# A change to a kernel

A Trainium2 kernel in raw Bass. Each change is traced through the code before it is run; then its result is given, and at the end why.

## The inputs

From the reference program:

~~~python
kernel_name = 'mk_conv_seq_d1_conv_nchw512_r4_563306'
_drawn_inputs = setup_inputs
def setup_inputs(seed: int=0):
    np.random.seed(seed)
    _w = jnp.asarray
    def _rec_inputs():
        import jax
        import jax.numpy as jnp
        _gk = jax.random.key(seed)
        x = -0.000125 + 0.9999 * jax.random.normal(jax.random.fold_in(_gk, 1), (16, 128, 16, 16), jnp.float32)
        return x
    x = _rec_inputs()
    def _L0_conv_setup():
        import jax, jax.numpy as jnp
        import numpy as np
        B, C, H, W, HEADS = (16, 128, 16, 16, 8)
        EPS = 1e-05
        key = jax.random.key(seed)
        ks = jax.random.split(key, 5)
        s = C ** (-0.5)
        return {'x': jax.random.normal(ks[0], (B, C, H, W), dtype=jnp.float32), 'Wq': jax.random.normal(ks[1], (C, C), dtype=jnp.float32) * s, 'Wk': jax.random.normal(ks[2], (C, C), dtype=jnp.float32) * s, 'Wv': jax.random.normal(ks[3], (C, C), dtype=jnp.float32) * s, 'Wo': jax.random.normal(ks[4], (C, C), dtype=jnp.float32) * s, 'gamma': jnp.ones((C,), dtype=jnp.float32), 'beta': jnp.zeros((C,), dtype=jnp.float32)}
    _L0_conv_all = _L0_conv_setup()
    _L0_conv_in = {k: v for k, v in _L0_conv_all.items() if k in ('Wq', 'Wk', 'Wv', 'Wo', 'gamma', 'beta')}
    del _L0_conv_all
    return {'x': x, 'L0_conv_Wq': _L0_conv_in['Wq'], 'L0_conv_Wk': _L0_conv_in['Wk'], 'L0_conv_Wv': _L0_conv_in['Wv'], 'L0_conv_Wo': _L0_conv_in['Wo'], 'L0_conv_gamma': _L0_conv_in['gamma'], 'L0_conv_beta': _L0_conv_in['beta']}
def setup_inputs(seed=0):
    import zlib
    import numpy as np
    out = dict(_drawn_inputs(seed))
    spreads = {'L0_conv_gamma': (1.0, 0.2), 'L0_conv_beta': (0.0, 0.1)}
    factors = {}
    for name, (base, spread) in spreads.items():
        noise = np.random.default_rng([zlib.crc32(name.encode()), seed]).standard_normal(out[name].shape)
        drawn = base * np.exp(spread * noise) if base else spread * noise
        out[name] = jnp.asarray(drawn.astype(out[name].dtype))
    for name, factor in factors.items():
        out[name] = (out[name] * factor).astype(out[name].dtype)
    return out
~~~

## The kernel

This version passes the check below. Lines that stand in the diff are not repeated here, as marked.

~~~python
from contextlib import ExitStack
import concourse.bass as bass
from concourse import mybir
ALU = mybir.AluOpType
ACT = mybir.ActivationFunctionType
AX = mybir.AxisListType
F32 = mybir.dt.float32
F32R = mybir.dt.float32r
BF16 = mybir.dt.bfloat16
B = 16
C = 128
N = 256
HEADS = 8
D = C // HEADS
# ... lines 15 to 42 stand in the diff
        wkv = w_sb[:, 0:2 * C]
        wq = w_sb[:, 2 * C:3 * C]
        woT = w_sb[:, 3 * C:4 * C]
# ... lines 46 to 67 stand in the diff
        rstd = sb("rstd", [C, 1])
# ... lines 69 to 85 stand in the diff
        w_lo_ready = sem("w_lo_ready")
        x_hi_ready = sem("x_hi_ready")
        x_lo_ready = sem("x_lo_ready")
        first_lo_ready = sem("first_lo_ready")
        kv_ready = sem("kv_ready")
        max_ready = sem("max_ready")
        shift_ready = sem("shift_ready")
        exp_ready = sem("exp_ready")
        sum_ready = sem("sum_ready")
        inv_ready = sem("inv_ready")
        probs_ready = sem("probs_ready")
        v_ready = sem("v_ready")
        ct_ready = sem("ct_ready")
        ct_masked = sem("ct_masked")
        u_ready = sem("u_ready")
        u_copied = sem("u_copied")
        a_ready = sem("a_ready")
        a_hi_ready = sem("a_hi_ready")
        a_lo_ready = sem("a_lo_ready")
        y_ready = sem("y_ready")
        y_copied = sem("y_copied")
        y_counted = sem("y_counted")
        aggregated = sem("aggregated")
        rstd_ready = sem("rstd_ready")
        mean_gamma_ready = sem("mean_gamma_ready")
        affine_ready = sem("affine_ready")
        std_ready = sem("std_ready")
# ... lines 113 to 171 stand in the diff
            blocks = same_head[:, :].rearrange("p (h d) -> p h d", d=D)
            nc.gpsimd.affine_select(out=blocks, in_=blocks, compare_op=ALU.is_ge, fill=0.0, base=0,
                                    pattern=[[-D, HEADS], [0, D]], channel_multiplier=1).then_inc(mask_step, 1)
            pool.wait_ge(mask_step, 3)
# ... lines 176 to 290 stand in the diff
                                    ALU.mult).then_inc(mean_gamma_ready, 1)
            dve.wait_ge(std_ready, 1)
            nc.vector.reciprocal(rstd[:, :], std[:, :]).then_inc(rstd_ready, 1)
            dve.wait_ge(rstd_ready, 1)
            nc.vector.tensor_tensor(scale[:, :], rstd[:, :], gamma_beta[:, 0:1], ALU.mult).then_inc(affine_ready, 1)
            dve.wait_ge(mean_gamma_ready, 1)
            nc.vector.scalar_tensor_tensor(out=shift[:, :], in0=mean_gamma[:, :], scalar=rstd[:, 0:1],
# ... lines 298 to 390 stand in the diff
    from concourse.bass_utils import run_bass_kernel_spmd
# ... lines 392 to 398 stand in the diff
    }
# ... lines 400 to 406 stand in the diff
~~~

## The check

Each version is built for the chip and then run in the instruction-level simulator with its race detector on. The run must end, and the outputs must be finite and agree with the reference within bounds. A version can fail by a data race, a semaphore race, a deadlock, NaN or inf, wrong values, a read of memory that it has not written, or a refusal by the build. The simulator fills memory that was never written with NaN and refuses most reads of bytes that still belong to an earlier tile.

## Change 1, to the kernel above

~~~diff
--- before.py
+++ after.py
@@ -15,28 +15,26 @@
 CH = N // 128
 T = 64
 PAIRS = B // 2
-PN = 2 * N
+GROUP = 4
 EPS = 1e-5
-EXTRA = 2
-LAST = PAIRS - 1
-IN_PSUM = PAIRS - 3
 LO_BY_VECTOR = 2
+IN_PSUM = 8
 WARM_UP = 7
+X_PIECES = [(0, 1), (1, 2), (2, 4), (4, 6), (6, 8), (8, 10), (10, 12), (12, 14), (14, 16)]
 STORES = [
-    (0, 1, [("vector", 0, 1)]),
-    (4, 6, [("vector", 4, 6)]),
-    (1, 2, [("vector", 1, 2)]),
-    (8, 12, [("vector", 8, 10), ("scalar", 10, 12)]),
-    (2, 4, [("vector", 2, 4)]),
-    (12, 16, [("vector", 12, 14), ("vector", 14, 16)]),
-    (6, 8, [("scalar", 6, 8)]),
+    (0, 2, "vector"),
+    (8, 10, "scalar"),
+    (2, 4, "vector"),
+    (4, 6, "vector"),
+    (10, 12, "scalar"),
+    (6, 8, "vector"),
+    (12, 14, "vector"),
+    (14, 16, "scalar"),
 ]
 def attention_batchnorm(nc: bass.Bass, x, w, affine, out):
     with ExitStack() as ctx:
         def sb(name, shape, dt=F32):
             return ctx.enter_context(nc.sbuf_tensor(name, shape, dt))
-        def ps(name, shape, dt=F32):
-            return ctx.enter_context(nc.psum_tensor(name, shape, dt))
         def sem(name):
             return ctx.enter_context(nc.semaphore(name))
         w_sb = sb("w_sb", [C, 4 * C])
@@ -46,22 +44,22 @@
         wkv_hi = sb("wkv_hi", [C, 2 * C], F32R)
         wkv_lo = sb("wkv_lo", [C, 2 * C], F32R)
         same_head = sb("same_head", [C, C])
-        identity = sb("identity", [C, 2, C], BF16)
+        identity = sb("identity", [C, GROUP, C], BF16)
         gamma_beta = sb("gamma_beta", [C, 2])
-        x_sb = sb("x_sb", [C, PAIRS, PN])
-        y_sb = sb("y_sb", [C, PAIRS, PN])
-        x_hi = sb("x_hi", [C, PAIRS, PN], F32R)
-        x_lo = sb("x_lo", [C, PAIRS, PN], F32R)
-        k_max = sb("k_max", [128, PAIRS, 2, CH * HEADS])
-        probs = sb("probs", [128, PAIRS, 2 * CH, C])
-        k_sum = sb("k_sum", [128, PAIRS, 2, CH * HEADS])
-        k_inv = sb("k_inv", [128, PAIRS, 2, CH * HEADS])
-        v_sb = sb("v_sb", [128, PAIRS, 2 * CH, C])
-        ct_sb = sb("ct_sb", [C, PAIRS, 2, C])
-        u_sb = sb("u_sb", [C, PAIRS, 2 * C])
-        a_hi = sb("a_hi", [C, PAIRS, 2 * C], F32R)
-        a_lo = sb("a_lo", [C, PAIRS, 2 * C], F32R)
-        stats = sb("stats", [C, (PAIRS + 1) * 6])
+        x_sb = sb("x_sb", [C, B, N])
+        y_sb = sb("y_sb", [C, B, N])
+        x_hi = sb("x_hi", [C, B, N], F32R)
+        x_lo = sb("x_lo", [C, B, N], F32R)
+        k_max = sb("k_max", [128, B, CH, HEADS])
+        probs = sb("probs", [128, B, CH, C])
+        k_sum = sb("k_sum", [128, B, CH * HEADS])
+        k_inv = sb("k_inv", [128, B, CH * HEADS])
+        v_sb = sb("v_sb", [128, B, CH, C])
+        ct_sb = sb("ct_sb", [C, B, C])
+        u_sb = sb("u_sb", [C, B, C])
+        a_hi = sb("a_hi", [C, B, C], F32R)
+        a_lo = sb("a_lo", [C, B, C], F32R)
+        stats = sb("stats", [C, PAIRS + 1, 6])
         mean_var = sb("mean_var", [C, 2])
         eps = sb("eps", [C, 1])
         std = sb("std", [C, 1])
@@ -69,17 +67,26 @@
         mean_gamma = sb("mean_gamma", [C, 1])
         scale = sb("scale", [C, 1])
         shift = sb("shift", [C, 1])
-        banks = ps("banks", [128, 8, 512])
-        def kv_bank(p):
-            return 6 if p == EXTRA else 2 * ((p - (p > EXTRA)) % 2)
-        def kv_before(p):
-            return max((q for q in range(p) if kv_bank(q) == kv_bank(p)), default=None)
-        def kv_ps(p):
-            return banks[:, kv_bank(p):kv_bank(p) + 2, :].rearrange("n i (g c) -> n (i g) c", g=CH)
+        banks = ctx.enter_context(nc.psum_tensor("banks", [128, 8, 512], F32))
+        def kv_bank(image):
+            return (4, 6, 0, 2, 0, 2, 0, 2)[image // 2] + image % 2
+        def kv_ps(lo, hi):
+            return banks[:, kv_bank(lo):kv_bank(lo) + hi - lo, :].rearrange("n i (g c) -> n i g c", g=CH)
+        def ct_ps(lo, hi):
+            return banks[:, 4, 0:(hi - lo) * T].rearrange("e (b d) -> e b d", d=T)
+        def u_ps(lo, hi):
+            return banks[:, 5, 0:(hi - lo) * C].rearrange("d (b o) -> d b o", o=C)
+        def a_ps(lo, hi):
+            return banks[:, 6, 0:(hi - lo) * C].rearrange("c (b o) -> c b o", o=C)
+        def y_ps(lo, hi):
+            if lo >= B - 2:
+                return banks[:, lo - B + 5:hi - B + 5, 0:N]
+            bank = 7 if lo < IN_PSUM else (lo - IN_PSUM) // 2
+            return banks[:, bank, lo % 2 * N:(lo % 2 + hi - lo) * N].rearrange("c (b n) -> c b n", n=N)
         wkv_landed = sem("wkv_landed")
         wqo_landed = sem("wqo_landed")
         affine_landed = sem("affine_landed")
-        x_landed = [sem(f"x_landed{i}") for i in range(6)]
+        x_landed = [sem(f"x_landed{i}") for i in range(len(X_PIECES))]
         mask_step = sem("mask_step")
         consts_ready = sem("consts_ready")
         w_hi_ready = sem("w_hi_ready")
@@ -113,59 +120,59 @@
         out_by_vector = sem("out_by_vector")
         out_by_scalar = sem("out_by_scalar")
         stored = sem("stored")
-        PIECES = [(0, 1), (1, 2), (2, 4), (4, 6), (6, 8), (8, 16)]
-        x_view = x_sb[:, :, :].rearrange("c p (b n) -> c (p b) n", n=N)
-        y_view = y_sb[:, :, :].rearrange("c p (b n) -> c (p b) n", n=N)
-        def parts(p, alone):
-            return [(0, 1), (1, 2)] if p in alone else [(0, 2)]
-        def run_slots(*stages):
-            for t in range(-8, PAIRS + 8):
-                for stage, back, alone, *some in stages:
-                    first, end = some or (0, PAIRS)
-                    if first <= t - back < end:
-                        for lo, hi in parts(t - back, alone):
-                            stage(t - back, lo, hi)
-        SOFTMAX = (0, 1, LAST)
-        CONTEXT = (LAST,)
-        def ct_ps(p, lo, hi):
-            return banks[:, 3 if (p, lo) == (LAST, 1) else 4, lo * T:hi * T]
-        def u_ps(p, lo, hi):
-            return banks[:, 1 if (p, lo) == (LAST, 1) else 5, lo * C:hi * C]
-        def a_ps(p, lo, hi):
-            return banks[:, 4 if (p, lo) == (LAST, 1) else 6, lo * C:hi * C]
-        def y_ps(p, lo, hi):
-            if p == LAST:
-                return banks[:, lo, 0:N]
-            return banks[:, 2 if p == IN_PSUM else 7, lo * N:hi * N]
-        def y_source(lo, hi):
-            if hi <= 2 * IN_PSUM:
-                return y_view[:, lo:hi, :]
-            if lo == 2 * LAST:
-                return banks[:, 0:2, 0:N]
-            return y_ps(lo // 2, 0, 2).rearrange("c (b n) -> c b n", n=N)
+        def in_memory(t, lo, hi):
+            if hi - lo == 1:
+                return t[lo // 2, :, lo % 2 * N:(lo % 2 + 1) * N]
+            return t[lo // 2:hi // 2].rearrange("p c n -> c p n")
+        def on_chip(t, lo, hi):
+            if hi - lo == 1:
+                return t[:, lo, :]
+            return t[:, lo:hi, :].rearrange("c (p i) n -> c p (i n)", i=2)
+        def outputs(maker, instruction, done):
+            for lo, hi, engine in STORES:
+                if engine == maker:
+                    source = y_sb[:, lo:hi, :] if lo < IN_PSUM else y_ps(lo, hi)
+                    instruction(y_sb[:, lo:hi, :], source).then_inc(done, 1)
         block = ctx.enter_context(nc.Block())
         @block.sync
         def _(sp):
-            for i, (lo, hi) in enumerate(PIECES):
-                sp.dma_start(x_view[:, lo:hi, :], x[lo:hi].rearrange("b c n -> c b n")).then_inc(x_landed[i], 16)
-                if i == 0:
-                    sp.dma_start(w_sb[:, 0:2 * C], w[:, 0:2 * C]).then_inc(wkv_landed, 16)
-                if i == 3:
-                    sp.dma_start(w_sb[:, 2 * C:4 * C], w[:, 2 * C:4 * C]).then_inc(wqo_landed, 16)
+            def load(i):
+                lo, hi = X_PIECES[i]
+                sp.dma_start(on_chip(x_sb, lo, hi), in_memory(x, lo, hi)).then_inc(x_landed[i], 16)
+            sp.dma_start(wkv, w[:, 0:2 * C]).then_inc(wkv_landed, 16)
+            load(0)
+            load(1)
+            load(2)
+            load(3)
+            load(4)
+            load(5)
+            sp.dma_start(w_sb[:, 2 * C:4 * C], w[:, 2 * C:4 * C]).then_inc(wqo_landed, 16)
+            load(6)
+            load(7)
+            load(8)
             sp.dma_start(gamma_beta[:, :], affine).then_inc(affine_landed, 16)
             vector_steps = scalar_steps = 0
-            for lo, hi, made_by in STORES:
-                for engine, _, _ in made_by:
-                    if engine == "vector":
-                        vector_steps += 1
-                        sp.wait_ge(out_by_vector, vector_steps)
-                    else:
-                        scalar_steps += 1
-                        sp.wait_ge(out_by_scalar, scalar_steps)
-                sp.dma_start(out[lo:hi].rearrange("b c n -> c b n"), y_view[:, lo:hi, :]).then_inc(stored, 16)
+            for lo, hi, maker in STORES:
+                if maker == "vector":
+                    vector_steps += 1
+                    sp.wait_ge(out_by_vector, vector_steps)
+                else:
+                    scalar_steps += 1
+                    sp.wait_ge(out_by_scalar, scalar_steps)
+                sp.dma_start(in_memory(out, lo, hi), on_chip(y_sb, lo, hi)).then_inc(stored, 16)
             sp.wait_ge(stored, 16 * len(STORES))
         @block.gpsimd
         def _(pool):
+            def split_lo(lo, hi):
+                pool.wait_ge(x_hi_ready, hi)
+                nc.gpsimd.tensor_tensor(x_lo[:, lo:hi, :], x_sb[:, lo:hi, :], x_hi[:, lo:hi, :].bitcast(F32),
+                                        ALU.subtract).then_inc(x_lo_ready, hi - lo)
+            def normalise(lo, hi):
+                pool.wait_ge(inv_ready, hi)
+                inv = k_inv[:, lo:hi, :].rearrange("n i (g o) -> n (i g) o", o=1)
+                heads = probs[:, lo:hi].rearrange("n i g (h d) -> n (i g h) d", d=D)
+                nc.gpsimd.tensor_tensor(heads, heads, inv.to_broadcast([128, (hi - lo) * CH * HEADS, D]),
+                                        ALU.mult).then_inc(probs_ready, hi - lo)
             nc.gpsimd.memset(same_head[:, :], 1.0).then_inc(mask_step, 1)
             nc.gpsimd.memset(identity[:, :, :], 0.0).then_inc(mask_step, 1)
             pool.wait_ge(mask_step, 2)
@@ -176,115 +183,201 @@
             nc.gpsimd.affine_select(out=blocks, in_=blocks, compare_op=ALU.is_ge, fill=0.0, base=D - 1,
                                     pattern=[[D, HEADS], [0, D]], channel_multiplier=-1).then_inc(consts_ready, 1)
             nc.gpsimd.affine_select(out=identity[:, :, :], in_=identity[:, :, :], compare_op=ALU.not_equal,
-                                    fill=1.0, base=0, pattern=[[0, 2], [-1, C]],
+                                    fill=1.0, base=0, pattern=[[0, GROUP], [-1, C]],
                                     channel_multiplier=1).then_inc(consts_ready, 1)
-            def split_lo(p, lo, hi):
-                px = slice(lo * N, hi * N)
-                pool.wait_ge(x_hi_ready, 2 * p + hi)
-                nc.gpsimd.tensor_tensor(x_lo[:, p, px], x_sb[:, p, px], x_hi[:, p, px].bitcast(F32),
-                                        ALU.subtract).then_inc(x_lo_ready, hi - lo)
-            def normalise(p, lo, hi):
-                pool.wait_ge(inv_ready, 2 * p + hi)
-                inv = k_inv[:, p, lo:hi, :].rearrange("n i (g o) -> n (i g) o", o=1)
-                heads = probs[:, p, CH * lo:CH * hi].rearrange("n g (h d) -> n (g h) d", d=D)
-                nc.gpsimd.tensor_tensor(heads, heads, inv.to_broadcast([128, (hi - lo) * CH * HEADS, D]),
-                                        ALU.mult).then_inc(probs_ready, hi - lo)
-            run_slots((normalise, -2, SOFTMAX), (split_lo, -6, SOFTMAX, LO_BY_VECTOR, PAIRS))
+            split_lo(2, 4)
+            split_lo(4, 6)
+            normalise(0, 2)
+            split_lo(6, 8)
+            split_lo(8, 10)
+            normalise(2, 4)
+            split_lo(10, 12)
+            normalise(4, 6)
+            split_lo(12, 14)
+            normalise(6, 8)
+            split_lo(14, 16)
+            normalise(8, 10)
+            normalise(10, 12)
+            normalise(12, 14)
+            normalise(14, 16)
         @block.scalar
         def _(act):
-            def split_hi(p, lo, hi):
-                for i, (first, end) in enumerate(PIECES):
-                    if 2 * p + lo <= first < 2 * p + hi:
-                        act.wait_ge(x_landed[i], 16)
-                px = slice(lo * N, hi * N)
-                nc.scalar.activation(x_hi[:, p, px], x_sb[:, p, px], ACT.Copy).then_inc(x_hi_ready, hi - lo)
-            def exponentials(p, lo, hi):
-                act.wait_ge(shift_ready, 2 * p + hi)
-                chunks = probs[:, p, CH * lo:CH * hi]
-                nc.scalar.activation(chunks, chunks, ACT.Exp).then_inc(exp_ready, hi - lo)
-            def copy_values(p, lo, hi):
-                act.wait_ge(shift_ready, 2 * p + hi)
-                chunks = slice(CH * lo, CH * hi)
-                nc.scalar.activation(v_sb[:, p, chunks], kv_ps(p)[:, chunks, C:2 * C],
+            def split_hi(lo, hi):
+                act.wait_ge(x_landed[X_PIECES.index((lo, hi))], 16)
+                nc.scalar.activation(x_hi[:, lo:hi, :], x_sb[:, lo:hi, :], ACT.Copy).then_inc(x_hi_ready, hi - lo)
+            def exponentials(lo, hi):
+                act.wait_ge(shift_ready, hi)
+                nc.scalar.activation(probs[:, lo:hi], probs[:, lo:hi], ACT.Exp).then_inc(exp_ready, hi - lo)
+            def copy_values(lo, hi):
+                act.wait_ge(shift_ready, hi)
+                nc.scalar.activation(v_sb[:, lo:hi], kv_ps(lo, hi)[:, :, :, C:2 * C],
                                      ACT.Copy).then_inc(v_ready, hi - lo)
-            def copy_u(p, lo, hi):
-                act.wait_ge(u_ready, 2 * p + hi)
-                nc.scalar.activation(u_sb[:, p, lo * C:hi * C], u_ps(p, lo, hi), ACT.Copy).then_inc(u_copied, hi - lo)
-            def split_a_hi(p, lo, hi):
-                act.wait_ge(a_ready, 2 * p + hi)
-                nc.scalar.activation(a_hi[:, p, lo * C:hi * C], a_ps(p, lo, hi), ACT.Copy
-                                     ).then_inc(a_hi_ready, hi - lo)
-            def copy_y(p, lo, hi):
-                act.wait_ge(y_ready, 2 * p + hi)
-                nc.scalar.activation(y_sb[:, p, :], y_ps(p, lo, hi), ACT.Copy).then_inc(y_copied, hi - lo)
-            run_slots((exponentials, 0, SOFTMAX), (copy_values, 0, SOFTMAX), (split_hi, -4, SOFTMAX),
-                      (split_a_hi, 3, CONTEXT), (copy_y, 4, CONTEXT, 0, IN_PSUM), (copy_u, 2, CONTEXT))
+            def copy_u(lo, hi):
+                act.wait_ge(u_ready, hi)
+                nc.scalar.activation(u_sb[:, lo:hi, :], u_ps(lo, hi), ACT.Copy).then_inc(u_copied, hi - lo)
+            def split_a_hi(lo, hi):
+                act.wait_ge(a_ready, hi)
+                nc.scalar.activation(a_hi[:, lo:hi, :], a_ps(lo, hi), ACT.Copy).then_inc(a_hi_ready, hi - lo)
+            def copy_y(lo, hi):
+                act.wait_ge(y_ready, hi)
+                nc.scalar.activation(y_sb[:, lo:hi, :], y_ps(lo, hi), ACT.Copy).then_inc(y_copied, hi - lo)
+            split_hi(0, 1)
+            split_hi(1, 2)
+            split_hi(2, 4)
+            exponentials(0, 1)
+            split_hi(4, 6)
+            exponentials(1, 2)
+            copy_values(0, 2)
+            split_hi(6, 8)
+            split_hi(8, 10)
+            exponentials(2, 4)
+            copy_values(2, 4)
+            exponentials(4, 6)
+            copy_values(4, 6)
+            split_hi(10, 12)
+            exponentials(6, 8)
+            copy_u(0, 2)
+            copy_values(6, 8)
+            split_a_hi(0, 2)
+            split_hi(12, 14)
+            exponentials(8, 10)
+            copy_u(2, 4)
+            copy_values(8, 10)
+            copy_y(0, 2)
+            split_a_hi(2, 4)
+            exponentials(10, 12)
+            copy_values(10, 12)
+            split_hi(14, 16)
+            copy_y(2, 4)
+            exponentials(12, 14)
+            copy_u(4, 8)
+            copy_values(12, 14)
+            split_a_hi(4, 8)
+            exponentials(14, 16)
+            copy_values(14, 16)
+            copy_y(4, 6)
+            copy_u(8, 12)
+            copy_y(6, 8)
+            split_a_hi(8, 12)
+            copy_u(12, 14)
+            split_a_hi(12, 14)
+            copy_u(14, 16)
+            split_a_hi(14, 16)
             act.wait_ge(aggregated, 1)
             nc.scalar.activation(std[:, :], mean_var[:, 1:2], ACT.Sqrt, bias=eps[:, 0:1]).then_inc(std_ready, 1)
             act.wait_ge(affine_ready, 2)
-            for engine, lo, hi in (step for _, _, made_by in STORES for step in made_by):
-                if engine == "scalar":
-                    nc.scalar.activation(y_view[:, lo:hi, :], y_source(lo, hi), ACT.Identity,
-                                         bias=shift[:, 0:1], scale=scale[:, 0:1]).then_inc(out_by_scalar, 1)
+            outputs("scalar", lambda to, of: nc.scalar.activation(to, of, ACT.Identity, bias=shift[:, 0:1],
+                                                                  scale=scale[:, 0:1]), out_by_scalar)
         @block.vector
         def _(dve):
+            def split_lo(lo, hi):
+                dve.wait_ge(x_hi_ready, hi)
+                nc.vector.tensor_tensor(x_lo[:, lo:hi, :], x_sb[:, lo:hi, :], x_hi[:, lo:hi, :].bitcast(F32),
+                                        ALU.subtract).then_inc(first_lo_ready, hi - lo)
+            def keys(lo, hi):
+                return kv_ps(lo, hi)[:, :, :, 0:C].rearrange("n i g (h d) -> n (i g) h d", d=D)
+            def largest_keys(lo, hi):
+                dve.wait_ge(kv_ready, hi)
+                nc.vector.tensor_reduce(k_max[:, lo:hi].rearrange("n i g h -> n (i g) h"), keys(lo, hi), AX.X,
+                                        ALU.max).then_inc(max_ready, hi - lo)
+            def shift_keys(lo, hi):
+                dve.wait_ge(max_ready, hi)
+                largest = k_max[:, lo:hi].rearrange("n i g (h o) -> n (i g) h o", o=1)
+                nc.vector.tensor_tensor(probs[:, lo:hi].rearrange("n i g (h d) -> n (i g) h d", d=D), keys(lo, hi),
+                                        largest.to_broadcast([128, (hi - lo) * CH, HEADS, D]),
+                                        ALU.subtract).then_inc(shift_ready, hi - lo)
+            def sum_heads(lo, hi):
+                dve.wait_ge(exp_ready, hi)
+                nc.vector.tensor_reduce(k_sum[:, lo:hi, :], probs[:, lo:hi].rearrange("n i g (h d) -> n (i g h) d", d=D),
+                                        AX.X, ALU.add).then_inc(sum_ready, hi - lo)
+            def invert_sums(lo, hi):
+                dve.wait_ge(sum_ready, hi)
+                nc.vector.reciprocal(k_inv[:, lo:hi, :], k_sum[:, lo:hi, :]).then_inc(inv_ready, hi - lo)
+            def mask_context(lo, hi):
+                dve.wait_ge(ct_ready, hi)
+                if lo == 0:
+                    dve.wait_ge(consts_ready, 2)
+                mask = same_head[:, :].rearrange("e (o t d) -> e o t d", o=1, t=2).to_broadcast([C, hi - lo, 2, T])
+                both = ct_ps(lo, hi).rearrange("e b (o d) -> e b o d", o=1).to_broadcast([C, hi - lo, 2, T])
+                nc.vector.tensor_tensor(ct_sb[:, lo:hi, :].rearrange("e b (t d) -> e b t d", t=2), both, mask,
+                                        ALU.mult).then_inc(ct_masked, hi - lo)
+            def split_a_lo(lo, hi):
+                dve.wait_ge(a_hi_ready, hi)
+                nc.vector.tensor_tensor(a_lo[:, lo:hi, :], a_ps(lo, hi), a_hi[:, lo:hi, :].bitcast(F32),
+                                        ALU.subtract).then_inc(a_lo_ready, hi - lo)
+            def count_y(lo, hi):
+                if lo < IN_PSUM:
+                    dve.wait_ge(y_copied, hi)
+                    y = y_sb[:, lo:hi, :]
+                else:
+                    dve.wait_ge(y_ready, hi)
+                    y = y_ps(lo, hi)
+                place = lo // 2 + (lo == B - 1)
+                nc.vector.bn_stats(stats[:, place, :], y.rearrange("c b n -> c (b n)")).then_inc(y_counted, 1)
             nc.vector.memset(eps[:, :], EPS)
             dve.wait_ge(wkv_landed, 16)
             nc.vector.tensor_copy(wkv_hi[:, :], wkv).then_inc(w_hi_ready, 1)
             dve.wait_ge(w_hi_ready, 1)
             nc.vector.tensor_tensor(wkv_lo[:, :], wkv, wkv_hi[:, :].bitcast(F32), ALU.subtract).then_inc(w_lo_ready, 1)
-            def split_lo(p, lo, hi):
-                dve.wait_ge(x_hi_ready, 2 * p + hi)
-                px = slice(lo * N, hi * N)
-                nc.vector.tensor_tensor(x_lo[:, p, px], x_sb[:, p, px], x_hi[:, p, px].bitcast(F32),
-                                        ALU.subtract).then_inc(first_lo_ready, hi - lo)
-            def keys(p, lo, hi):
-                return kv_ps(p)[:, CH * lo:CH * hi, 0:C].rearrange("n g (h d) -> n g h d", d=D)
-            def largest_keys(p, lo, hi):
-                dve.wait_ge(kv_ready, 2 * p + hi)
-                nc.vector.tensor_reduce(k_max[:, p, lo:hi, :], keys(p, lo, hi), AX.X, ALU.max
-                                        ).then_inc(max_ready, hi - lo)
-            def shift_keys(p, lo, hi):
-                dve.wait_ge(max_ready, 2 * p + hi)
-                largest = k_max[:, p, lo:hi, :].rearrange("n i (g h o) -> n (i g) h o", g=CH, o=1)
-                nc.vector.tensor_tensor(probs[:, p, CH * lo:CH * hi].rearrange("n g (h d) -> n g h d", d=D),
-                                        keys(p, lo, hi), largest.to_broadcast([128, (hi - lo) * CH, HEADS, D]),
-                                        ALU.subtract).then_inc(shift_ready, hi - lo)
-            def sum_heads(p, lo, hi):
-                dve.wait_ge(exp_ready, 2 * p + hi)
-                nc.vector.tensor_reduce(k_sum[:, p, lo:hi, :],
-                                        probs[:, p, CH * lo:CH * hi].rearrange("n g (h d) -> n (g h) d", d=D),
-                                        AX.X, ALU.add).then_inc(sum_ready, hi - lo)
-            def invert_sums(p, lo, hi):
-                dve.wait_ge(sum_ready, 2 * p + hi)
-                nc.vector.reciprocal(k_inv[:, p, lo:hi, :], k_sum[:, p, lo:hi, :]).then_inc(inv_ready, hi - lo)
-            def mask_context(p, lo, hi):
-                dve.wait_ge(ct_ready, 2 * p + hi)
-                if p == 0:
-                    dve.wait_ge(consts_ready, 2)
-                mask = same_head[:, :].rearrange("e (o t d) -> e o t d", o=1, t=2).to_broadcast([C, hi - lo, 2, T])
-                both = ct_ps(p, lo, hi).rearrange("e (b o d) -> e b o d", b=hi - lo, o=1).to_broadcast([C, hi - lo, 2, T])
-                nc.vector.tensor_tensor(ct_sb[:, p, lo:hi].rearrange("e b (t d) -> e b t d", t=2), both, mask,
-                                        ALU.mult).then_inc(ct_masked, hi - lo)
-            def split_a_lo(p, lo, hi):
-                dve.wait_ge(a_hi_ready, 2 * p + hi)
-                nc.vector.tensor_tensor(a_lo[:, p, lo * C:hi * C], a_ps(p, lo, hi),
-                                        a_hi[:, p, lo * C:hi * C].bitcast(F32),
-                                        ALU.subtract).then_inc(a_lo_ready, hi - lo)
-            def count_y(p, lo, hi):
-                if p < IN_PSUM:
-                    dve.wait_ge(y_copied, 2 * p + hi)
-                    y = y_sb[:, p, :]
-                else:
-                    dve.wait_ge(y_ready, 2 * p + hi)
-                    y = y_ps(p, lo, hi)
-                nc.vector.bn_stats(stats[:, (p + lo) * 6:(p + lo + 1) * 6], y).then_inc(y_counted, 1)
-            run_slots((split_lo, -1, SOFTMAX, 0, LO_BY_VECTOR), (largest_keys, 0, SOFTMAX),
-                      (mask_context, 3, CONTEXT), (shift_keys, 0, SOFTMAX, 0, 2),
-                      (shift_keys, 0, SOFTMAX, 3, PAIRS), (sum_heads, 1, SOFTMAX), (split_a_lo, 4, CONTEXT),
-                      (invert_sums, 1, SOFTMAX), (shift_keys, 0, SOFTMAX, 2, 3), (count_y, 5, CONTEXT))
+            split_lo(0, 1)
+            split_lo(1, 2)
+            largest_keys(0, 1)
+            shift_keys(0, 1)
+            largest_keys(1, 2)
+            shift_keys(1, 2)
+            sum_heads(0, 2)
+            invert_sums(0, 2)
+            largest_keys(2, 4)
+            shift_keys(2, 4)
+            largest_keys(4, 6)
+            shift_keys(4, 6)
+            sum_heads(2, 4)
+            invert_sums(2, 4)
+            mask_context(0, 2)
+            largest_keys(6, 8)
+            shift_keys(6, 8)
+            sum_heads(4, 6)
+            invert_sums(4, 6)
+            mask_context(2, 4)
+            largest_keys(8, 10)
+            split_a_lo(0, 2)
+            shift_keys(8, 10)
+            sum_heads(6, 8)
+            invert_sums(6, 8)
+            largest_keys(10, 12)
+            shift_keys(10, 12)
+            count_y(0, 2)
+            split_a_lo(2, 4)
+            sum_heads(8, 10)
+            invert_sums(8, 10)
+            largest_keys(12, 14)
+            mask_context(4, 8)
+            shift_keys(12, 14)
+            sum_heads(10, 12)
+            invert_sums(10, 12)
+            count_y(2, 4)
+            largest_keys(14, 16)
+            shift_keys(14, 16)
+            sum_heads(12, 14)
+            split_a_lo(4, 8)
+            invert_sums(12, 14)
+            mask_context(8, 12)
+            sum_heads(14, 16)
+            invert_sums(14, 16)
+            count_y(4, 6)
+            count_y(6, 8)
+            split_a_lo(8, 12)
+            mask_context(12, 14)
+            mask_context(14, 16)
+            count_y(8, 10)
+            split_a_lo(12, 14)
+            count_y(10, 12)
+            split_a_lo(14, 16)
+            count_y(12, 14)
+            count_y(14, 15)
+            count_y(15, 16)
             dve.wait_ge(y_counted, PAIRS + 1)
-            nc.vector.bn_aggr(mean_var[:, :], stats[:, :]).then_inc(aggregated, 1)
+            nc.vector.bn_aggr(mean_var[:, :], stats[:, :, :].rearrange("c p s -> c (p s)")).then_inc(aggregated, 1)
             dve.wait_ge(aggregated, 1)
             dve.wait_ge(affine_landed, 16)
             nc.vector.tensor_tensor(mean_gamma[:, :], mean_var[:, 0:1], gamma_beta[:, 0:1],
@@ -298,93 +391,125 @@
                                            in1=gamma_beta[:, 1:2], op0=ALU.mult, op1=ALU.subtract,
                                            reverse1=True).then_inc(affine_ready, 1)
             dve.wait_ge(affine_ready, 2)
-            for engine, lo, hi in (step for _, _, made_by in STORES for step in made_by):
-                if engine == "vector":
-                    nc.vector.tensor_scalar(y_view[:, lo:hi, :], y_source(lo, hi), scale[:, 0:1], shift[:, 0:1],
-                                            ALU.mult, ALU.add).then_inc(out_by_vector, 1)
+            outputs("vector", lambda to, of: nc.vector.tensor_scalar(to, of, scale[:, 0:1], shift[:, 0:1],
+                                                                     ALU.mult, ALU.add), out_by_vector)
         @block.tensor
         def _(pe):
-            def project(p, lo, hi):
-                if p == 0:
+            def project(lo, hi):
+                if lo == 0:
                     pe.wait_ge(w_hi_ready, 1)
+                pe.wait_ge(x_hi_ready, hi)
+                if lo >= 8:
+                    pe.wait_ge(v_ready, hi - 4)
+                def pass_over(image, xs, ws, start, stop):
+                    for g in range(CH):
+                        last = nc.tensor.matmul(kv_ps(image, image + 1)[:, 0, g, :], xs[:, image, g * 128:(g + 1) * 128],
+                                                ws[:, :], start=start and g == 0, stop=stop, skip_group_check=True)
+                    return last
                 for image in range(lo, hi):
-                    pe.wait_ge(x_hi_ready, 2 * p + hi)
-                    q = kv_before(p)
-                    if q is not None:
-                        pe.wait_ge(v_ready, 2 * q + (image + 1 if q in SOFTMAX else 2))
-                    def pass_over(xs, ws, start, stop):
-                        for g in range(CH * image, CH * image + CH):
-                            last = nc.tensor.matmul(kv_ps(p)[:, g, :], xs[:, p, g * 128:(g + 1) * 128], ws[:, :],
-                                                    start=start and g == CH * image, stop=stop, skip_group_check=True)
-                        return last
-                    pass_over(x_hi, wkv_hi, True, False)
-                    if p == 0:
-                        pe.wait_ge(w_lo_ready, 1)
-                    pass_over(x_hi, wkv_lo, False, False)
-                    if p < LO_BY_VECTOR:
-                        pe.wait_ge(first_lo_ready, 2 * p + hi)
-                    else:
-                        pe.wait_ge(x_lo_ready, 2 * (p - LO_BY_VECTOR) + hi)
-                    pass_over(x_lo, wkv_hi, False, True).then_inc(kv_ready, 1)
-            def context(p, lo, hi):
-                pe.wait_ge(probs_ready, 2 * p + hi)
-                pe.wait_ge(v_ready, 2 * p + hi)
-                if p >= 1:
-                    pe.wait_ge(ct_masked, 2 * p)
+                    pass_over(image, x_hi, wkv_hi, True, False)
+                if lo == 0:
+                    pe.wait_ge(w_lo_ready, 1)
                 for image in range(lo, hi):
-                    ct = ct_ps(p, lo, hi)[:, (image - lo) * T:(image - lo + 1) * T]
+                    pass_over(image, x_hi, wkv_lo, False, False)
+                if lo < LO_BY_VECTOR:
+                    pe.wait_ge(first_lo_ready, hi)
+                else:
+                    pe.wait_ge(x_lo_ready, hi - LO_BY_VECTOR)
+                for image in range(lo, hi):
+                    pass_over(image, x_lo, wkv_hi, False, True).then_inc(kv_ready, 1)
+            def context(lo, hi):
+                pe.wait_ge(probs_ready, hi)
+                pe.wait_ge(v_ready, hi)
+                if lo > 0:
+                    pe.wait_ge(ct_masked, lo)
+                for image in range(lo, hi):
+                    ct = ct_ps(lo, hi)[:, image - lo, :]
                     for g in range(CH):
                         for t in range(0, C, T):
-                            last = nc.tensor.matmul(ct[t:t + T, :], v_sb[:, p, image * CH + g, t:t + T],
-                                                    probs[:, p, image * CH + g, t:t + T], start=(g == 0),
-                                                    stop=(g == CH - 1), tile_position=(0, t), skip_group_check=True)
+                            last = nc.tensor.matmul(ct[t:t + T, :], v_sb[:, image, g, t:t + T],
+                                                    probs[:, image, g, t:t + T], start=(g == 0), stop=(g == CH - 1),
+                                                    tile_position=(0, t), skip_group_check=True)
                 last.then_inc(ct_ready, hi - lo)
-            def times_wo(p, lo, hi):
-                if p == 0:
+            def times_wo(lo, hi):
+                if lo == 0:
                     pe.wait_ge(wqo_landed, 16)
-                pe.wait_ge(ct_masked, 2 * p + hi)
-                if p >= 1:
-                    pe.wait_ge(u_copied, 2 * p)
+                pe.wait_ge(ct_masked, hi)
+                if lo > 0:
+                    pe.wait_ge(u_copied, lo)
                 for image in range(lo, hi):
-                    u = u_ps(p, lo, hi)[:, (image - lo) * C:(image - lo + 1) * C]
-                    last = nc.tensor.matmul(u, ct_sb[:, p, image, :], woT, start=True, stop=True,
-                                            skip_group_check=True)
+                    last = nc.tensor.matmul(u_ps(lo, hi)[:, image - lo, :], ct_sb[:, image, :], woT, start=True,
+                                            stop=True, skip_group_check=True)
                 last.then_inc(u_ready, hi - lo)
-            def times_wq(p, lo, hi):
-                if p == 0:
+            def times_wq(lo, hi):
+                a = a_ps(lo, hi).rearrange("c b o -> c (b o)")
+                if lo == 0:
+                    pe.wait_ge(v_ready, 4)
                     pe.wait_ge(consts_ready, 2)
-                    pe.wait_ge(v_ready, 2 * (EXTRA + 1))
                 else:
-                    pe.wait_ge(a_lo_ready, 2 * p)
-                if (p, lo) == (LAST, 1):
-                    pe.wait_ge(ct_masked, 2 * LAST + 1)
-                nc.tensor.matmul(a_ps(p, lo, hi), identity[:, 0, :], identity[:, lo:hi, :].rearrange("c b o -> c (b o)"),
+                    pe.wait_ge(a_lo_ready, lo)
+                nc.tensor.matmul(a, identity[:, 0, :], identity[:, 0:hi - lo, :].rearrange("c b o -> c (b o)"),
                                  start=True, stop=False)
-                pe.wait_ge(u_copied, 2 * p + hi)
-                nc.tensor.matmul(a_ps(p, lo, hi), wq, u_sb[:, p, lo * C:hi * C], start=False, stop=True
-                                 ).then_inc(a_ready, hi - lo)
-            def apply(p, lo, hi):
-                pe.wait_ge(a_hi_ready, 2 * p + hi)
-                if p in (IN_PSUM, LAST):
-                    pe.wait_ge(v_ready, 2 * PAIRS)
-                elif p >= 1:
-                    pe.wait_ge(y_copied, 2 * min(p, IN_PSUM))
+                pe.wait_ge(u_copied, hi)
+                nc.tensor.matmul(a, wq, u_sb[:, lo:hi, :].rearrange("d b o -> d (b o)"), start=False,
+                                 stop=True).then_inc(a_ready, hi - lo)
+            def apply(lo, hi):
+                pe.wait_ge(a_hi_ready, hi)
+                if lo >= IN_PSUM:
+                    pe.wait_ge(v_ready, 14 if lo < 12 else 16)
+                elif lo > 0:
+                    pe.wait_ge(y_copied, lo)
+                else:
+                    pe.wait_ge(v_ready, 4)
                 def pass_over(a, xs, start, stop):
                     for image in range(lo, hi):
-                        y = y_ps(p, image, image + 1)
-                        last = nc.tensor.matmul(y, a[:, p, image * C:(image + 1) * C], xs[:, p, image * N:(image + 1) * N],
-                                                start=start and image == lo, stop=stop, skip_group_check=True)
-                    return last
+                        first_of_bank = image in (lo, B - 1)
+                        last = nc.tensor.matmul(y_ps(lo, hi)[:, image - lo, :], a[:, image, :], xs[:, image, :],
+                                                start=start and first_of_bank, stop=stop, skip_group_check=True)
+                        if stop:
+                            last.then_inc(y_ready, 1)
                 pass_over(a_hi, x_hi, True, False)
                 pass_over(a_hi, x_lo, False, False)
-                pe.wait_ge(a_lo_ready, 2 * p + hi)
-                last = pass_over(a_lo, x_hi, False, True)
-                last.then_inc(y_ready, hi - lo)
+                pe.wait_ge(a_lo_ready, hi)
+                pass_over(a_lo, x_hi, False, True)
             zeros = nc.const_aps.tensor(0.0, [128, 128], F32)
             for _ in range(WARM_UP):
                 nc.tensor.matmul(banks[:, 7, 0:128], zeros, zeros, start=True, stop=True)
-            run_slots((project, 0, SOFTMAX), (times_wo, 4, CONTEXT, 0, 1), (context, 3, CONTEXT),
-                      (times_wq, 4, CONTEXT), (apply, 5, CONTEXT), (times_wo, 3, CONTEXT, 1, PAIRS))
+            project(0, 1)
+            project(1, 2)
+            project(2, 4)
+            project(4, 6)
+            context(0, 2)
+            project(6, 8)
+            project(8, 10)
+            times_wo(0, 2)
+            context(2, 4)
+            times_wq(0, 2)
+            project(10, 12)
+            times_wo(2, 4)
+            apply(0, 2)
+            times_wq(2, 4)
+            project(12, 14)
+            context(4, 8)
+            apply(2, 4)
+            times_wo(4, 8)
+            project(14, 16)
+            times_wq(4, 8)
+            context(8, 12)
+            apply(4, 6)
+            times_wo(8, 12)
+            apply(6, 8)
+            times_wq(8, 12)
+            context(12, 14)
+            context(14, 16)
+            times_wo(12, 14)
+            apply(8, 10)
+            times_wq(12, 14)
+            times_wo(14, 16)
+            apply(10, 12)
+            times_wq(14, 16)
+            apply(12, 14)
+            apply(14, 16)
 def kernel(x, L0_conv_Wq, L0_conv_Wk, L0_conv_Wv, L0_conv_Wo, L0_conv_gamma, L0_conv_beta):
     import numpy as np
     import concourse.bacc as bacc
@@ -392,7 +517,7 @@
     x = np.asarray(x)
     shape = x.shape
     arrays = {
-        "x_dram": np.ascontiguousarray(x).reshape(B, C, N),
+        "x_dram": np.ascontiguousarray(x.reshape(PAIRS, 2, C, N).transpose(0, 2, 1, 3)).reshape(PAIRS, C, 2 * N),
         "w_dram": np.concatenate([np.asarray(L0_conv_Wk).T, np.asarray(L0_conv_Wv).T,
                                   np.asarray(L0_conv_Wq), np.asarray(L0_conv_Wo).T], axis=1),
         "affine_dram": np.stack([np.asarray(L0_conv_gamma), np.asarray(L0_conv_beta)], axis=1),
@@ -400,7 +525,8 @@
     nc = bacc.Bacc("TRN2", target_bir_lowering=False, num_devices=1)
     args = [nc.dram_tensor(n, a.shape, mybir.dt.from_np(a.dtype), kind="ExternalInput").ap()
             for n, a in arrays.items()]
-    args.append(nc.dram_tensor("out_dram", (B, C, N), F32, kind="ExternalOutput").ap())
+    args.append(nc.dram_tensor("out_dram", (PAIRS, C, 2 * N), F32, kind="ExternalOutput").ap())
     attention_batchnorm(nc, *args)
     result = run_bass_kernel_spmd(nc, [arrays], core_ids=[0])
-    return result.results[0]["out_dram"].reshape(shape)
+    pairs = result.results[0]["out_dram"].reshape(PAIRS, C, 2, N)
+    return pairs.transpose(0, 2, 1, 3).reshape(shape)
~~~

### Trace

1. The hunks in order.
- Constants: `GROUP=4`, `IN_PSUM=8`, nine `X_PIECES`, and a new `STORES` with one engine per store.
- Tiles: re-indexed by image instead of by pair; `identity` is [C,4,C] and `stats` is [C,9,6].
- PSUM maps: `kv_bank`, `ct_ps` (bank 4), `u_ps` (5), `a_ps` (6), `y_ps`; `x_landed` has nine semaphores.
- Helpers: `in_memory`, `on_chip` and `outputs` replace `run_slots` and the views.
- SP: new load order and new store waits.
- Pool, ACT, DVE, PE: explicit call lists replace the slots.
- Host: `x_dram` and `out_dram` become [8, C, 512].

2. Host and DMA layout. `x.reshape(PAIRS, 2, C, N).transpose(0, 2, 1, 3)` puts image 2p+i at columns i*256 of pair p. Load (1,2) takes `t[0, :, 256:512]` into `x_sb[:, 1, :]`. Load (2,4) takes pair 1 as [C,1,512] against `"c (p i) n -> c p (i n)"`, where i has step 256 and merges with n. Stores use the same helpers, and the host inverts the transpose. Every `split_hi` argument is an entry of `X_PIECES`, so `index` succeeds, and each piece has its own semaphore waited to 16. Closed.

3. First use of the kv banks. By `kv_bank`, images 0,1 use banks 4,5; images 2,3 use 6,7; images 4,5, 8,9 and 12,13 use 0,1; images 6,7, 10,11 and 14,15 use 2,3. Reuse starts at `lo >= 8` with `pe.wait_ge(v_ready, hi - 4)`. Project(8,10) waits for 6, so copy_values(4,6) has finished, and that copy waited for `shift_ready` 6, so the DVE reads are over. Project(14,16) waits for 12, covering images 10,11. The warm-up writes bank 7 on PE only, ahead of project(2,4), and the Trainium skill's tensor page has matmuls complete in program order. Closed.

4. Are banks 4 to 7 freed before their second role?
- Bank 4: context(0,2) waits for `probs_ready` 2 and `v_ready` 2, which covers every reader of kv images 0 and 1.
- Bank 5: times_wo(0,2) comes later on PE.
- Bank 6: times_wq(0,2) does `pe.wait_ge(v_ready, 4)`.
- Bank 7: apply(0,2) does the same.

Later groups: context waits `ct_masked, lo`, times_wo waits `u_copied, lo`, times_wq waits `a_lo_ready, lo`, apply waits `y_copied, lo`. For times_wq(8,12) the value 8 is reached by split_a_lo(4,8), which itself waited for the ACT read through `a_hi_ready`. Closed.

5. y left in PSUM. Images 8,9 go to bank 0, 10,11 to bank 1, 12,13 to bank 2, image 14 to bank 3 and 15 to bank 4. Applies (8,10) and (10,12) wait for `v_ready` 14, so copy_values(12,14) has left banks 0,1. Applies (12,14) and (14,16) wait for 16, which frees banks 2,3. Does bank 4 still hold ct of images 14,15 being read? Apply(14,16) waits for `a_hi_ready` 16, which needs `a_ready` 16, which needs `u_copied` 16, which needs `u_ready` 16, whose times_wo waits for `ct_masked` 16. The mask has read bank 4, so it is free.

6. Collisions while y is read. `count_y(14,15)` wakes at `y_ready` 15, when the last pass of image 15 may still run, but that matmul writes bank 4 and the read is on bank 3. A two-image bank is read only at `hi`, after both last matmuls. In the outputs ACT reads banks 0, 1, 3 and 4 while DVE reads bank 2. No bank has two engines at once.

7. Accumulation bits. In `project` each image owns a bank, and only g=0 of the first pass starts; the Trainium skill's PSUM page says this clears the whole bank's bits, so g=1 overwrites and the later passes add. Images lo and lo+1 interleave in different banks. In `apply`, `first_of_bank = image in (lo, B - 1)`: a shared bank starts once, on its first image, and image 15, alone in bank 4, starts for itself. Context finishes one image's sums before the next image starts in bank 4, so four images of 64 columns are safe. For `a`, one identity matmul starts all 512 columns and wq adds over the same 512. Widths are 4*128*4 = 2048 bytes for u and a, exactly one bank. Closed.

8. Counts on split semaphores. `first_lo_ready` gets 1 then 2 from DVE; project(0,1) waits 1 and project(1,2) waits 2. Pool's splits start at image 2, and project(2,4) waits `hi - 2` = 2, project(14,16) waits 14. The group calls increment by 4, and apply(4,6) needing `a_lo_ready` 6 passes at 8. `y_ready` rises by 1 per image on one engine. Closed.

9. Deadlock, start. PE reaches context(0,2) after project(4,6), needing x_hi 6 and x_lo 4. ACT's split_hi(4,6) follows exponentials(0,1), which needs only shift 1. Pool's split_lo(4,6) precedes normalise(0,2), which needs `inv_ready` 2; DVE does that before largest_keys(2,4). Project(8,10) needs v_ready 6, which ACT gives after shift 6; DVE reaches it before its first mask_context. No cycle.

10. Deadlock, middle. DVE's split_a_lo(0,2) waits on ACT's split_a_hi(0,2), which follows exponentials(6,8) (shift 8, already issued on DVE) and copy_u(0,2). PE times_wq(0,2) follows context(2,4), needing probs 4, which Pool gives after inv 4. DVE's count_y(0,2) needs ACT copy_y(0,2), behind exponentials(8,10) with shift 10, issued earlier, and copy_u(2,4), whose mask_context(2,4) is also earlier. DVE's mask_context(4,8) needs probs 8 and PE past project(12,14): Pool has inv 8, and x_hi 14 comes from split_hi(12,14), already passed. Count_y(2,4) needs copy_y(2,4) behind split_hi(14,16), which waits on DMA only. No cycle.

11. Deadlock, end. DVE mask_context(8,12) needs context(8,12), behind times_wq(4,8) with u_copied 8 and a_lo 4, both met. Count_y(6,8) needs copy_y(6,8), behind copy_u(8,12), whose mask is earlier on DVE. Context(14,16) waits for ct_masked 14, which DVE gives in mask_context(12,14) before needing ct 16. Times_wq(14,16) waits for a_lo 14, which DVE reaches after count_y(8,10); apply(8,10) precedes it on PE. Count_y(10,12) needs apply(10,12), also ahead of times_wq(14,16). No cycle.

12. Statistics. `place` runs 0..6 for the first seven pairs, then 7 for image 14 and 15//2 + 1 = 8 for image 15. Nine increments meet `PAIRS + 1` = 9, all nine slots written before `bn_aggr`. The one-image merge of `"c b n -> c (b n)"` on banks[:, 3:4, 0:256] has b of size 1, so no stride is lost.

13. Operands. `identity` is filled for all four copies with pattern `[[0, GROUP], [-1, C]]`, after `mask_step` 2, and PE waits `consts_ready` 2. Pool touches only SBUF: x, probs, k_inv and the constants. No DVE instruction takes two PSUM tensors: split_a_lo pairs PSUM with SBUF. kv merges (i g) with steps 512 and 2*256, consistent. SBUF sizes hardly change; identity adds 512 bytes.

14. Outputs. Vector stores in SP's order are (0,2), (2,4), (4,6), (6,8), (12,14), the order in which `outputs` walks the same list; scalar likewise. Images under 8 are normalised in place on DVE after `y_counted` 9, the rest from PSUM into unwritten y_sb columns. `stored` ends at 128.

15. Forecast: no fault was found. The riskiest new access is y of image 15 in bank 4, shared with ct, closed by `pe.wait_ge(ct_masked, hi)` in times_wo(14,16) through the chain to `a_hi_ready` 16. The residual doubt is a builder refusal of some reshaped pattern. The version should pass.

Verdict before the run: it passes the check (chance of passing: 88 in 100).

### Result

The version passed the check. It also gave the right result on a Trainium2 chip.

## Why change 1 passed

A near version failed with a data race:

~~~text
PsumBankConflict: PSUM bank conflict (core 0): DVE READ(banks) and the earlier PE WRITE(banks) both use PSUM bank 3, partitions 0-31, and nothing orders them: the earlier instruction is PE instruction #243 and engine DVE is only synchronized with PE instructions through #242.
Prior Instruction I-687 :  PE Matmult out=[dt.float32@banks_set+1792:[[4096, 128], [1, 256]]] in=[dt.float32r@x_hi_set+3840:[[4096, 128], [1, 256]], dt.float32r@a_lo_set+1920:[[2048, 128], [1, 128]]] start_tensor_calc=False stop_tensor_calc=True tile_size=(128, 128) tile_position=(0, 0)  update:S[y_ready]++1
[cut]
~~~

From that version to this one:

~~~diff
--- before.py
+++ after.py
@@ -80,4 +80,6 @@
             return banks[:, 6, 0:(hi - lo) * C].rearrange("c (b o) -> c b o", o=C)
         def y_ps(lo, hi):
+            if lo >= B - 2:
+                return banks[:, lo - B + 5:hi - B + 5, 0:N]
             bank = 7 if lo < IN_PSUM else (lo - IN_PSUM) // 2
             return banks[:, bank, lo % 2 * N:(lo % 2 + hi - lo) * N].rearrange("c (b n) -> c b n", n=N)
@@ -462,6 +464,7 @@
                 def pass_over(a, xs, start, stop):
                     for image in range(lo, hi):
+                        first_of_bank = image in (lo, B - 1)
                         last = nc.tensor.matmul(y_ps(lo, hi)[:, image - lo, :], a[:, image, :], xs[:, image, :],
-                                                start=start and image == lo, stop=stop, skip_group_check=True)
+                                                start=start and first_of_bank, stop=stop, skip_group_check=True)
                         if stop:
                             last.then_inc(y_ready, 1)
~~~

The place nearest to breaking is the last pair of y tiles. `apply` raises `y_ready` once per image, so `count_y(14, 15)` waits only for 15 and may read image 14 while the final `a_lo` matmul of image 15 still runs.

In the near version `y_ps` placed both images in bank 3, since (14 - 8) // 2 = 3. The named PE write starts at `banks_set+1792` = 3*512 + 256, the second half of that bank. The columns are disjoint, but the message objects to the shared bank and partitions. The Trainium skill's PSUM page states the rule: two engines must not touch one bank and quadrant at once, whatever the address.

Here `return banks[:, lo - B + 5:hi - B + 5, 0:N]` keeps image 14 in bank 3 and puts image 15 in bank 4, so the early read no longer meets that write. Bank 4 then needs its own start, which `first_of_bank = image in (lo, B - 1)` gives. Its earlier ct contents were read before `a_hi_ready` reached 16: the mask precedes `u`, its copy, `a` and `split_a_hi`. Earlier shared y banks are counted only at `hi`, after both images' last matmuls.

The trace in hindsight. The forecast was right. Step 6 decided the point on which the near version failed: `count_y(14,15)` may wake at 15, but image 15 writes bank 4. Steps 5 and 7 supply what the move needs: bank 4 is free of ct by then, and image 15 starts its own accumulation. Step 15 ranks the reuse of bank 4 as riskiest; its chain holds. The result settles step 15's open doubt about a builder refusal of a reshaped pattern. The chip result is reported as right too.

To carry over. When a change signals completion per tile instead of per group, check whether the tile read early shares a PSUM bank and quadrant with one still being written; if it is moved to another bank, check that bank's last reader and its own `start`.
